# A change to a kernel

A Trainium2 kernel in raw Bass. Each change is traced through the code before it is run; then its result is given, and at the end why.

## The kernel

This version passes the check below. Parts that the changes do not touch are left out, as marked.

~~~python
import concourse.bass as bass
from concourse import mybir
from contextlib import ExitStack
def audio_tower_kernel(nc, x, Wq, bq, Wk, bk, Wv, bv, Wp, bp, W_in, W_out, out):
    F32, F32R = mybir.dt.float32, mybir.dt.float32r
    ALU = mybir.AluOpType
    ACT = mybir.ActivationFunctionType
    AX = mybir.AxisListType
    NBATCH, ROWS, D = x.shape
    SEGMENT, DILATION = 128, 2
    SEGTOK = SEGMENT // DILATION
    NTOK = -(-ROWS // SEGMENT) * SEGTOK
    P = 128
    NT = NTOK // P
    LAST = (ROWS - (NT - 1) * P * DILATION + DILATION - 1) // DILATION
    HD = 16
    HEADS = D // HD
    CH = D // 2
    GH = CH // HD
    NODES = W_in.shape[0]
    XD = D + NODES
    LEAVES = 32
    PAIRS = NBATCH // 2
    BANK = 512
    PAD = 256
    SCALE = float(D) ** -0.5
    EPS = 1e-5
    TREE_STEPS = 11
    A0 = 128
    B0 = D - A0
    SETUP_LOADS = 22
    STEPS_AT_END = 5.0
    ctx = ExitStack()
    with ctx:
        def sb(name, shape, dt=F32):
            return ctx.enter_context(nc.sbuf_tensor(name, shape, dt))
        def sem(name):
            return ctx.enter_context(nc.semaphore(name))
        ident = sb("ident", [P, P])
        head_mask = sb("head_mask", [CH, CH])
        w_nat = sb("w_nat", [CH, 3, 2, 2 * A0])
        w_hi = sb("w_hi", [P, 2, 3 * D], F32R)
        w_lo = sb("w_lo", [P, 2, 3 * D], F32R)
        wp_nat = sb("wp_nat", [CH, 2, D])
        wp_ext = sb("wp_ext", [CH, 2, XD])
        w_in = sb("w_in", [NODES, D])
        w_in_sum = sb("w_in_sum", [NODES, 1])
        w_in_mean = sb("w_in_mean", [NODES, 1])
        w_in_c = sb("w_in_c", [NODES, D])
        router = sb("router", [CH, 2, NODES])
        bq_raw = sb("bq_raw", [64, D])
        bq_round = sb("bq_round", [64, D], F32R)
        bq_split = sb("bq_split", [64, D], F32R)
        ones_r = sb("ones_r", [64, P], F32R)
        bk_col = sb("bk_col", [CH, 2])
        bv_col = sb("bv_col", [CH, 2])
        bp_col = sb("bp_col", [CH, 2])
        bp_row = sb("bp_row", [1, XD])
        head_share = sb("head_share", [1, CH])
        bv_diag = sb("bv_diag", [CH, 2, CH])
        m_const = sb("m_const", [CH, 2, XD])
        w_out_raw = sb("w_out_raw", [P, D])
        w_out_round = sb("w_out_round", [P, D], F32R)
        w_out_split = sb("w_out_split", [P, D], F32R)
        minus_half = sb("minus_half", [P, NT])
        x_tok = [sb(f"x_tok{i}", [P, NT, XD + 1]) for i in range(2)]
        x_ch = sb("x_ch", [CH, 2, NT, P + NODES])
        s_max = sb("s_max", [P, NT])
        seg_p = sb("seg_p", [P, NT, SEGTOK])
        seg_pt = sb("seg_pt", [P, NT, P])
# ... lines 71 to 83 left out
        k_sum = sb("k_sum", [CH, 2])
# ... lines 85 to 109 left out
        psum = ctx.enter_context(nc.psum_tensor("psum", [P, 8 * BANK], F32))
        def bank(b, n=1):
            return psum[:, b * BANK:(b + n) * BANK]
        def tiles_in(b, width):
            return bank(b, 2).rearrange("p (t c) -> p t c", c=PAD)[:, 0:NT, 0:width]
# ... lines 115 to 118 left out
        SW = P + NODES
# ... lines 120 to 126 left out
        q_ch_ps = [bank(3 + c) for c in range(2)]
        mix_ps = bank(5)[0:CH, 0:2 * XD].rearrange("p (g c) -> p g c", c=XD)
        out_ps = tiles_in(1, XD)
        const_built, tiles_cleared = sem("const_built"), sem("tiles_cleared")
        weights_loaded, w_transposed, wp_transposed = sem("weights_loaded"), sem("w_transposed"), sem("wp_transposed")
        setup_dve, router_ready = sem("setup_dve"), sem("router_ready")
        router_t_done, wp_router_done, bp_router_done = sem("router_t_done"), sem("wp_router_done"), sem("bp_router_done")
        m_const_done, const_ready = sem("m_const_done"), sem("const_ready")
        x_loaded = [sem("x_loaded0"), sem("x_loaded1")]
        x_ch_done, x_ch_copied = sem("x_ch_done"), sem("x_ch_copied")
        s_done, s_max_done, x_router_copied, s_shifted = sem("s_done"), sem("s_max_done"), sem("x_router_copied"), sem("s_shifted")
        seg_exp_done, seg_pt_done, seg_pt_copied = sem("seg_exp_done"), sem("seg_pt_done"), sem("seg_pt_copied")
# ... lines 139 to 152 left out
        gelu_done, coef_high_done, coef_done = sem("gelu_done"), sem("coef_high_done"), sem("coef_done")
# ... lines 154 to 157 left out
        def wait(eng, semaphore, count):
            if not (isinstance(count, int) and count <= 0):
                eng.wait_ge(semaphore, count)
        def wait_first(eng, semaphore, count):
            eng.wait_ge(semaphore, count)
            eng.nop().then_inc(wait_passed, 1)
        def schedule(eng, slot, looped=PAIRS - 1):
            slot(None, None, (0, 0), None)
            slot(None, (0, 0), (0, 1), None)
            slot((0, 0), (0, 1), (1, 0), None)
            slot((0, 1), (1, 0), (1, 1), None)
            with eng.Fori(1, looped) as j:
                slot((j, 0), (j, 1), (j + 1, 0), j - 1)
                slot((j, 1), (j + 1, 0), (j + 1, 1), None)
            for j in range(looped, PAIRS - 1):
                slot((j, 0), (j, 1), (j + 1, 0), j - 1)
                slot((j, 1), (j + 1, 0), (j + 1, 1), None)
            last = PAIRS - 1
            slot((last, 0), (last, 1), None, last - 1)
            slot((last, 1), None, None, None)
            slot(None, None, None, last)
        def number(batch):
            return 2 * batch[0] + batch[1]
# ... lines 181 to 183 left out
        block = ctx.enter_context(nc.Block())
        @block.sync
        def _(sp):
            for m, w in enumerate((Wq, Wv, Wk)):
                rows = w.rearrange("(h o) i -> o h i", h=2)
                sp.dma_start(w_nat[:, m, :, 0:D], rows).then_inc(weights_loaded, 16)
                sp.dma_start(w_nat[:, m, :, D:2 * A0], rows[:, :, A0:D]).then_inc(weights_loaded, 16)
            sp.dma_start(wp_nat[:, :, :], Wp.rearrange("(h o) i -> o h i", h=2)).then_inc(weights_loaded, 16)
            sp.dma_start(w_in[:, :], W_in).then_inc(weights_loaded, 16)
            for col, b in ((bk_col, bk), (bv_col, bv), (bp_col, bp)):
                sp.dma_start(col[:, :], b.rearrange("(g c) -> c g", g=2),
                             allow_slow_non_contiguous=True).then_inc(weights_loaded, 16)
            sp.dma_start(bp_row[0:1, 0:D], bp.rearrange("(a c) -> a c", a=1)).then_inc(weights_loaded, 16)
            sp.wait_ge(tiles_cleared, 4)
            for part in (0, 32):
                sp.dma_start(bq_raw[part:part + 1, :], bq.rearrange("(a c) -> a c", a=1)).then_inc(weights_loaded, 16)
            first = NODES // 2
            for s in range(4):
                at = s * LEAVES
                sp.dma_start(w_out_raw[at:at + NODES - 1, :], W_out[1:NODES, :]).then_inc(weights_loaded, 16)
                sp.dma_start(w_out_raw[at + NODES - 1:at + NODES - 1 + NODES - first, :],
                             W_out[NODES - 1:NODES, :].to_broadcast([NODES - first, D])).then_inc(weights_loaded, 16)
            def load_x(batch):
                j, p = batch
                rows = x[bass.ds(number(batch), 1), :, :].rearrange("a r c -> (a r) c")
                whole = rows[0:(NT - 1) * P * DILATION, :].rearrange("(t q s) c -> q t s c", q=P, s=DILATION)
                sp.dma_start(x_tok[p][:, 0:NT - 1, 0:D], whole[:, :, 0, :]).then_inc(x_loaded[p], 16)
                rest = rows[(NT - 1) * P * DILATION:ROWS, :].rearrange("(q s) c -> q s c", s=DILATION)
                sp.dma_start(x_tok[p][0:LAST, NT - 1, 0:D], rest[:, 0, :]).then_inc(x_loaded[p], 16)
            load_x((0, 0))
            load_x((0, 1))
            def store(pair):
                sp.wait_ge(result_done, pair + 1)
                dst = out[bass.ds(2 * pair, 2), :, :].rearrange("a (t q) c -> q (a t) c", q=P)
                sp.dma_start(dst, result[:, :, :]).then_inc(stored, 16)
            def slot(b, n, m, pair):
                if n is not None and not (isinstance(n[0], int) and n[0] + 1 >= PAIRS):
                    sp.wait_ge(h_done, number(n) + 1)
                    load_x((n[0] + 1, n[1]))
                if pair is not None:
                    store(pair)
            schedule(sp, slot, looped=PAIRS - 2)
            sp.wait_ge(stored, 16 * PAIRS)
        @block.gpsimd
        def _(pool):
            nc.gpsimd.memset(x_tok[0][:, :, :], 0.0).then_inc(tiles_cleared, 1)
            nc.gpsimd.memset(x_tok[1][:, :, :], 0.0).then_inc(tiles_cleared, 1)
            nc.gpsimd.memset(bq_raw[:, :], 0.0).then_inc(tiles_cleared, 1)
            nc.gpsimd.memset(w_out_raw[:, :], 0.0).then_inc(tiles_cleared, 1)
            nc.gpsimd.memset(ident[:, :], 0.0).then_inc(const_built, 1)
            nc.gpsimd.memset(head_mask[:, :], float(HD) ** -0.5).then_inc(const_built, 1)
            pool.wait_ge(const_built, 2)
            nc.gpsimd.affine_select(out=ident[:, :], in_=ident[:, :], compare_op=ALU.not_equal, fill=1.0,
                                    base=0, pattern=[[-1, P]], channel_multiplier=1).then_inc(const_built, 1)
            heads = head_mask[:, :].rearrange("p (g c) -> p g c", c=HD)
            nc.gpsimd.affine_select(out=heads, in_=heads, compare_op=ALU.is_ge, fill=0.0, base=0,
                                    pattern=[[-HD, GH], [0, HD]], channel_multiplier=1).then_inc(const_built, 1)
            pool.wait_ge(const_built, 4)
            nc.gpsimd.affine_select(out=heads, in_=heads, compare_op=ALU.is_ge, fill=0.0, base=HD - 1,
                                    pattern=[[HD, GH], [0, HD]], channel_multiplier=-1).then_inc(const_built, 1)
            nc.gpsimd.memset(ones_r[:, :].bitcast(F32), 1.0).then_inc(const_built, 1)
            nc.gpsimd.memset(head_share[:, :], 1.0 / HEADS).then_inc(const_built, 1)
            nc.gpsimd.memset(minus_half[:, :], -0.5).then_inc(const_built, 1)
            nc.gpsimd.memset(coef[:, :, :], 0.0).then_inc(const_built, 1)
            nc.gpsimd.memset(seg_pt[:, :, :], 0.0).then_inc(const_built, 1)
            pool.wait_ge(const_built, 10)
            pool.wait_ge(x_loaded[0], 32)
            for i in range(2):
                nc.gpsimd.memset(x_tok[i][:, :, XD:XD + 1], 1.0).then_inc(const_built, 1)
            HALF = NODES // 2
            flat_logits = logits[:, :, :, :].rearrange("p b t n -> p (b t) n")
            def step(pair, k, instruction):
                instruction.then_inc(tree_step, 1)
                wait_first(pool, tree_step, TREE_STEPS * pair + k if isinstance(pair, int) else pair * TREE_STEPS + k)
            def twice(a):
                return a.unsqueeze(3).to_broadcast([P, 2 * NT, a.shape[2], 2])
# ... lines 260 to 282 left out
            def slot(b, n, m, pair):
                if pair is not None:
                    tree_paths(pair)
                if pair is not None:
                    tree_coefficients(pair)
                if n is not None:
                    wait_first(pool, moments1_done, NT * (number(n) + 1))
                    nc.gpsimd.tensor_scalar(var1[:, :], moments1[:, :, 1], EPS, None, ALU.add).then_inc(var1_done, 1)
                    pool.wait_ge(var1_done, number(n) + 1)
                    nc.gpsimd.tensor_tensor(rstd1[:, :], var1[:, :], minus_half[:, :], ALU.pow).then_inc(rstd1_done, 1)
                if pair is not None:
                    split_coefficients(pair)
                if b is not None:
                    pool.wait_ge(q_rsum_done, number(b) + 1)
                    wait(pool, q_ch_done, 2 * number(b))
                    by_head = q_norm[:, :, :].rearrange("p t (h c) -> p t h c", c=HD)
                    nc.gpsimd.tensor_tensor(by_head, q_exp[:, :, :].rearrange("p t (h c) -> p t h c", c=HD),
                                            q_rsum[:, :, :].unsqueeze(3).to_broadcast([P, NT, HEADS, HD]),
                                            ALU.mult).then_inc(q_norm_done, 1)
                if n is not None:
                    pool.wait_ge(y_high_done, number(n) + 1)
                    high = y_split[:, :, 0:D]
                    nc.gpsimd.tensor_tensor(y_split[:, :, D:2 * A0].bitcast(F32R), y[:, :, A0:D],
                                            high[:, :, A0:D], ALU.subtract).then_inc(y_split_done, 1)
                    nc.gpsimd.tensor_tensor(y_split[:, :, 2 * A0:3 * P].bitcast(F32R), y[:, :, 0:A0],
                                            high[:, :, 0:A0], ALU.subtract).then_inc(y_split_done, 1)
                if b is not None:
                    wait_first(pool, moments2_done, NT * (number(b) + 1))
                    nc.gpsimd.tensor_scalar(var2[:, :], moments2[:, :, 1], EPS, None, ALU.add).then_inc(var2_done, 1)
                    pool.wait_ge(var2_done, number(b) + 1)
                    nc.gpsimd.tensor_tensor(rstd2[:, :], var2[:, :], minus_half[:, :], ALU.pow).then_inc(rstd2_done, 1)
                    pool.wait_ge(rstd2_done, number(b) + 1)
                    wait(pool, gelu_done, b[0])
                    nc.gpsimd.tensor_tensor(logits[:, b[1], :, :], h2_ext[:, b[1], :, D:XD],
                                            rstd2[:, :].unsqueeze(2).to_broadcast([P, NT, NODES]),
                                            ALU.mult).then_inc(logits_done, 1)
            schedule(pool, slot)
        @block.scalar
        def _(act):
            def slot(b, n, m, pair):
                if b is not None:
                    for c in range(3):
                        act.wait_ge(yt_done, 3 * number(b) + c + 1)
                        nc.scalar.activation(yt[:, c, :], yt_ps[c][:, 0:NT * P], ACT.Copy).then_inc(yt_copied, 1)
                if m is not None:
                    for c in range(2):
                        act.wait_ge(x_ch_done, 2 * number(m) + c + 1)
                        nc.scalar.activation(x_ch[:, c, :, 0:P],
                                             x_ch_ps[c][0:CH, 0:NT * P].rearrange("p (t c) -> p t c", c=P),
                                             ACT.Copy).then_inc(x_ch_copied, 1)
                if n is not None:
                    act.wait_ge(seg_rz_done, number(n) + 1)
                    for t in range(NT):
                        nc.scalar.activation(h_ext[n[1]][:, t, :], h_ps[:, t, 0:XD], ACT.Copy,
                                             scale=seg_rz[:, t:t + 1]).then_inc(h_copied, 1)
                if pair is not None:
                    act.wait_ge(logits_done, 2 * pair + 2)
                    wait(act, coef_done, pair)
                    nc.scalar.activation(gelu[:, :, :], logits[:, :, :, :].rearrange("p b t n -> p (b t) n"),
                                         ACT.Gelu).then_inc(gelu_done, 1)
                if b is not None:
                    act.wait_ge(k_shift_done, number(b) + 1)
                    for g in range(2):
                        nc.scalar.activation(k_exp[:, g, :], k_ps[g][0:CH, 0:NT * P], ACT.Exp,
# ... lines 347 to 376 left out
        def _(dve):
            steps = [0]
            def step(instruction):
                steps[0] += 1
                instruction.then_inc(setup_dve, 1)
                dve.wait_ge(setup_dve, steps[0])
            dve.wait_ge(weights_loaded, 16 * SETUP_LOADS)
            step(nc.vector.tensor_reduce(w_in_sum[:, :], w_in[:, :], AX.X, ALU.add))
            step(nc.vector.tensor_scalar(w_in_mean[:, :], w_in_sum[:, :], 1.0 / D, None, ALU.mult))
            nc.vector.tensor_scalar(w_in_c[:, :], w_in[:, :], w_in_mean[:, 0:1], None, ALU.subtract).then_inc(router_ready, 1)
            w_ps = bank(0, 3).rearrange("p (m c) -> p m c", c=BANK)[:, :, 0:2 * D].rearrange("p m (a o) -> p a m o", a=2)
            dve.wait_ge(w_transposed, 1)
            for a in range(2):
                nc_hi = w_hi[:, a, :].rearrange("p (m o) -> p m o", m=3)
                step(nc.vector.tensor_copy(nc_hi, w_ps[:, a]))
                step(nc.vector.tensor_tensor(w_lo[:, a, :].rearrange("p (m o) -> p m o", m=3), w_ps[:, a],
                                             nc_hi.bitcast(F32), ALU.subtract))
            dve.wait_ge(wp_transposed, 1)
            step(nc.vector.tensor_copy(wp_ext[:, :, 0:D], bank(3)[0:CH, 0:2 * D].rearrange("p (g c) -> p g c", g=2)))
            step(nc.vector.tensor_copy(bq_round[:, :], bq_raw[:, :]))
            step(nc.vector.tensor_copy(bq_split[0:32, :], bq_round[0:32, :].bitcast(F32)))
            step(nc.vector.tensor_tensor(bq_split[32:64, :], bq_raw[32:64, :], bq_round[32:64, :].bitcast(F32), ALU.subtract))
            step(nc.vector.tensor_copy(w_out_round[:, :], w_out_raw[:, :]))
            step(nc.vector.tensor_copy(w_out_split[0:64, :], w_out_round[0:64, :].bitcast(F32)))
            step(nc.vector.tensor_tensor(w_out_split[64:P, :], w_out_raw[64:P, :], w_out_round[64:P, :].bitcast(F32), ALU.subtract))
            dve.wait_ge(router_t_done, 1)
            router_ps = bank(4)[0:CH, 0:2 * NODES].rearrange("p (g n) -> p g n", g=2)
            nc.vector.tensor_copy(router[:, :, :], router_ps).then_inc(router_ready, 1)
            step(nc.vector.tensor_copy(x_ch[:, :, :, P:P + NODES],
                                       router_ps.unsqueeze(2).to_broadcast([CH, 2, NT, NODES])))
            dve.wait_ge(wp_router_done, 1)
            step(nc.vector.tensor_copy(wp_ext[:, :, D:XD], bank(5)[0:CH, 0:2 * NODES].rearrange("p (g n) -> p g n", g=2)))
            dve.wait_ge(bp_router_done, 1)
            step(nc.vector.tensor_copy(bp_row[0:1, D:XD], bank(6)[0:1, 0:NODES]))
            for g in range(2):
                step(nc.vector.tensor_scalar(bv_diag[:, g, :], head_mask[:, :], bv_col[:, g:g + 1], None, ALU.mult))
            nc.vector.tensor_copy(k_sum[:, :], bk_col[:, :]).then_inc(router_ready, 1)
            dve.wait_ge(m_const_done, 1)
            step(nc.vector.tensor_copy(m_const[:, :, :], bank(7)[0:CH, 0:2 * XD].rearrange("p (g c) -> p g c", g=2)))
            nc.vector.nop().then_inc(const_ready, 1)
            def by_head(a):
                return a.rearrange("p t (h c) -> p t h c", c=HD)
            def seg_half(s):
                return slice(s * SEGTOK, (s + 1) * SEGTOK)
            def moments(source, stats, stats_done, result_, result_done_, count):
                for t in range(NT):
                    nc.vector.bn_stats(stats[:, t, :], source[:, t, 0:D]).then_inc(stats_done, 1)
                wait_first(dve, stats_done, NT * count)
                for t in range(NT):
                    nc.vector.bn_aggr(result_[:, t, :], stats[:, t, :]).then_inc(result_done_, 1)
            def slot(b, n, m, pair):
# ... lines 428 to 477 left out
                if m is not None:
# ... lines 479 to 484 left out
                    for s in range(2):
                        h = seg_half(s)
                        nc.vector.tensor_tensor(seg_p[h, :, :], s_ps[h, :, h],
                                                s_max[h, :].unsqueeze(2).to_broadcast([SEGTOK, NT, SEGTOK]),
                                                ALU.subtract).then_inc(s_shifted, 1)
                if m is not None:
                    dve.wait_ge(seg_pt_done, nm + 1)
                    dve.wait_ge(x_router_copied, nm + 1)
                    for s in range(2):
                        h = seg_half(s)
                        nc.vector.tensor_copy(seg_pt[h, :, h], seg_pt_ps[:, :, h]).then_inc(seg_pt_copied, 1)
                if pair is not None:
                    dve.wait_ge(ffn_done, pair + 1)
# ... lines 498 to 500 left out
                if b is not None:
                    dve.wait_ge(out_done, NT * (nb + 1))
                    wait(dve, logits_done, nb - 1)
                    wait(dve, result_done, b[0])
                    nc.vector.tensor_tensor(h2_ext[:, b[1], :, :], out_ps, h_ext[b[1]][:, :, :], ALU.add).then_inc(h2_done, 1)
                    dve.wait_ge(h2_done, nb + 1)
                    moments(h2_ext[:, b[1]], stats2, stats2_done, moments2, moments2_done, nb + 1)
            schedule(dve, slot)
        @block.tensor
        def _(pe):
            pe.wait_ge(weights_loaded, 16 * SETUP_LOADS)
            pe.wait_ge(const_built, 12)
            for m in range(3):
                for a in range(2):
                    for h in range(2):
                        at = a * D + h * CH
                        last = nc.tensor.transpose(bank(m)[:, at:at + CH], w_nat[:, m, h, a * A0:(a + 1) * A0], ident[0:CH, 0:CH])
            last.then_inc(w_transposed, 1)
            for e in range(2):
                for h in range(2):
                    at = e * D + h * CH
                    last = nc.tensor.transpose(bank(3)[0:CH, at:at + CH], wp_nat[:, h, e * CH:(e + 1) * CH], ident[0:CH, 0:CH])
            last.then_inc(wp_transposed, 1)
            pe.wait_ge(router_ready, 1)
            for g in range(2):
                last = nc.tensor.transpose(bank(4)[0:CH, g * NODES:(g + 1) * NODES], w_in_c[:, g * CH:(g + 1) * CH],
                                           ident[0:NODES, 0:NODES])
            last.then_inc(router_t_done, 1)
            pe.wait_ge(router_ready, 2)
            for e in range(2):
                for h in range(2):
                    last = nc.tensor.matmul(bank(5)[0:CH, e * NODES:(e + 1) * NODES], wp_nat[:, h, e * CH:(e + 1) * CH],
                                            router[:, h, :], start=(h == 0), stop=(h == 1))
            last.then_inc(wp_router_done, 1)
            for h in range(2):
                last = nc.tensor.matmul(bank(6)[0:1, 0:NODES], bp_col[:, h:h + 1], router[:, h, :], start=(h == 0), stop=(h == 1))
            last.then_inc(bp_router_done, 1)
            pe.wait_ge(router_ready, 3)
            for g in range(2):
                o = bank(7)[0:CH, g * XD:(g + 1) * XD]
                nc.tensor.matmul(o, bv_diag[:, g, :], wp_ext[:, g, :], start=True, stop=False)
                last = nc.tensor.matmul(o, head_share[0:1, :], bp_row[0:1, :], start=False, stop=True)
            last.then_inc(m_const_done, 1)
            pe.wait_ge(const_ready, 1)
            HIGH_A, B_CHUNK, LOW_A = range(3)
            passes = [(HIGH_A, w_hi, 0), (HIGH_A, w_lo, 0), (LOW_A, w_hi, 0), (B_CHUNK, w_hi, 1), (B_CHUNK, w_lo, 1)]
            def transposes(out_, tiles, width):
                for t, tile in enumerate(tiles):
                    last_ = nc.tensor.transpose(out_[0:width, t * P:(t + 1) * P], tile, ident[:, :])
                return last_
            def slot(b, n, m, pair):
# ... lines 552 to 560 left out
                def queries_and_values(t):
                    for i, (c, w, a) in enumerate(passes):
                        last_ = nc.tensor.matmul(qv_ps[:, t, 0:2 * D], yt[:, c, t * P:(t + 1) * P], w[:, a, 0:2 * D],
                                                 start=(i == 0), stop=(i == len(passes) - 1))
                        if i == 0:
                            nc.tensor.matmul(qv_ps[:, t, 0:D], ones_r[:, :], bq_split[:, :],
                                             start=False, stop=False, skip_group_check=True)
                    last_.then_inc(qv_done, 1)
                def scores(t):
                    for c in range(2):
                        last_ = nc.tensor.matmul(s_ps[:, t, :], x_ch[:, c, t, 0:P], x_ch[:, c, t, :],
                                                 start=(c == 0), stop=(c == 1))
                    last_.then_inc(s_done, 1)
                def query_transposes(g):
                    transposes(q_ch_ps[g], [q_norm[:, t, g * CH:(g + 1) * CH] for t in range(NT)], CH).then_inc(q_ch_done, 1)
                def mixed(t):
                    for g in range(2):
                        last_ = nc.tensor.matmul(out_ps[:, t, :], q_ch[:, g, t * P:(t + 1) * P], mix[:, g, :],
                                                 start=(g == 0), stop=(g == 1))
                    last_.then_inc(out_done, 1)
                if b is not None:
                    pe.wait_ge(y_split_done, 2 * (nb + 1))
                    for c in range(3):
                        if c == 2 and b[1] == 1:
                            wait(pe, result_done, b[0])
                        transposes(yt_ps[c], [y_split[:, t, c * P:(c + 1) * P] for t in range(NT)], P).then_inc(yt_done, 1)
                if m is not None:
                    pe.wait_ge(x_loaded[m[1]], 32 * (m[0] + 1))
                    for c in range(2):
                        transposes(x_ch_ps[c], [x_tok[m[1]][:, t, c * CH:(c + 1) * CH] for t in range(NT)], CH).then_inc(x_ch_done, 1)
                if n is not None:
                    pe.wait_ge(seg_pt_copied, 2 * (nn + 1))
                    wait(pe, h2_done, nn - 1)
                    for t in range(NT):
                        last_ = nc.tensor.matmul(h_ps[:, t, :], seg_pt[:, t, :], x_tok[n[1]][:, t, :], start=True, stop=True)
                    last_.then_inc(h_done, 1)
                if b is not None:
                    pe.wait_ge(yt_copied, 3 * (nb + 1))
                    keys(0)
                    keys(1)
                    if m is not None:
                        pe.wait_ge(x_ch_copied, 2 * (nm + 1))
                    for t in range(NT):
                        queries_and_values(t)
                if m is not None:
                    pe.wait_ge(x_ch_copied, 2 * (nm + 1))
                    if pair is not None:
                        scores(0)
                if b is not None:
                    pe.wait_ge(k_exp_done, 2 * (nb + 1))
                    for t in range(NT):
                        for g in range(2):
# ... lines 613 to 642 left out
                if b is not None:
                    pe.wait_ge(q_ch_copied, 2 * (nb + 1))
                    pe.wait_ge(mix_ready, 2 * (nb + 1))
                    if n is not None:
                        pe.wait_ge(h_copied, NT * (nn + 1))
                    mixed(0)
                    mixed(1)
                if m is not None:
                    wait_first(pe, seg_exp_done, nm + 1)
                    for t in range(NT):
                        last_ = nc.tensor.transpose(seg_pt_ps[:, t, :], seg_p[:, t, :], ident[:, :])
                    last_.then_inc(seg_pt_done, 1)
                if pair is not None:
                    pe.wait_ge(coef_t_copied, 2 * pair + 2)
                    if b is not None:
                        pe.wait_ge(mix_ready, 2 * (nb + 1))
                    for t in range(2 * NT):
                        last_ = nc.tensor.matmul(ffn_ps[:, t, :], coef_t[:, t // NT, t % NT * P:(t % NT + 1) * P], w_out_split[:, :],
                                                 start=True, stop=True)
                    last_.then_inc(ffn_done, 1)
                if b is not None:
                    mixed(2)
            schedule(pe, slot)
    return nc
_INS = ["x", "L0_attn_Wq", "L0_attn_bq", "L0_attn_Wk", "L0_attn_bk", "L0_attn_Wv", "L0_attn_bv", "L0_attn_Wp",
        "L0_attn_bp", "L0_ffn_weights_in", "L0_ffn_weights_out"]
def kernel(**inputs):
# ... lines 670 to 675 left out
    for name in _INS:
        a = _np.ascontiguousarray(inputs[name])
        arrays[f"in_{name}_dram"] = a
        args.append(nc.dram_tensor(f"in_{name}_dram", a.shape, _mybir.dt.from_np(a.dtype), kind="ExternalInput").ap())
    batches, rows, width = inputs["x"].shape
    tokens = -(-rows // 128) * 64
    args.append(nc.dram_tensor("out_0_dram", (batches, tokens, width), _mybir.dt.float32, kind="ExternalOutput").ap())
# ... lines 683 to 686 left out
~~~

## The check

Each version is built for the chip and then run in the instruction-level simulator with its race detector on. The run must end, and the outputs must be finite and agree with the reference within bounds. A version can fail by a data race, a semaphore race, a deadlock, NaN or inf, wrong values, a read of memory that it has not written, or a refusal by the build. The simulator fills memory that was never written with NaN and refuses most reads of bytes that still belong to an earlier tile.

## Change 1, to the kernel above

~~~diff
--- before.py
+++ after.py
@@ -28,7 +28,7 @@
     TREE_STEPS = 11
     A0 = 128
     B0 = D - A0
-    SETUP_LOADS = 22
+    CONSTANTS = 11
     STEPS_AT_END = 5.0
     ctx = ExitStack()
     with ctx:
@@ -127,11 +127,19 @@
         q_ch_ps = [bank(3 + c) for c in range(2)]
         mix_ps = bank(5)[0:CH, 0:2 * XD].rearrange("p (g c) -> p g c", c=XD)
         out_ps = tiles_in(1, XD)
-        const_built, tiles_cleared = sem("const_built"), sem("tiles_cleared")
-        weights_loaded, w_transposed, wp_transposed = sem("weights_loaded"), sem("w_transposed"), sem("wp_transposed")
-        setup_dve, router_ready = sem("setup_dve"), sem("router_ready")
-        router_t_done, wp_router_done, bp_router_done = sem("router_t_done"), sem("wp_router_done"), sem("bp_router_done")
-        m_const_done, const_ready = sem("m_const_done"), sem("const_ready")
+        w_ps = bank(3, 3).rearrange("p (m c) -> p m c", c=BANK)[:, :, 0:2 * D].rearrange("p m (a o) -> p a m o", a=2)
+        wp_ps = bank(2)[0:CH, 0:2 * D].rearrange("p (g c) -> p g c", g=2)
+        router_ps = bank(0)[0:CH, 0:2 * NODES].rearrange("p (g n) -> p g n", g=2)
+        wp_router_ps = bank(1)[0:CH, 0:2 * NODES].rearrange("p (g n) -> p g n", g=2)
+        bp_router_ps = bank(1)[0:1, 2 * NODES:3 * NODES]
+        m_const_ps = bank(3)[0:CH, 0:2 * XD].rearrange("p (g c) -> p g c", g=2)
+        ident_built, const_built, tiles_cleared = sem("ident_built"), sem("const_built"), sem("tiles_cleared")
+        w_in_loaded, w_loaded, wp_loaded = sem("w_in_loaded"), sem("w_loaded"), sem("wp_loaded")
+        biases_loaded, w_out_loaded = sem("biases_loaded"), sem("w_out_loaded")
+        w_transposed, wp_transposed, router_transposed = sem("w_transposed"), sem("wp_transposed"), sem("router_transposed")
+        w_in_centred, router_ready, w_high_done = sem("w_in_centred"), sem("router_ready"), sem("w_high_done")
+        wp_router_done, setup_dve = sem("wp_router_done"), sem("setup_dve")
+        wp_ready, m_const_done, const_ready = sem("wp_ready"), sem("m_const_done"), sem("const_ready")
         x_loaded = [sem("x_loaded0"), sem("x_loaded1")]
         x_ch_done, x_ch_copied = sem("x_ch_done"), sem("x_ch_copied")
         s_done, s_max_done, x_router_copied, s_shifted = sem("s_done"), sem("s_max_done"), sem("x_router_copied"), sem("s_shifted")
@@ -166,7 +174,9 @@
             slot(None, (0, 0), (0, 1), None)
             slot((0, 0), (0, 1), (1, 0), None)
             slot((0, 1), (1, 0), (1, 1), None)
-            with eng.Fori(1, looped) as j:
+            slot((1, 0), (1, 1), (2, 0), 0)
+            slot((1, 1), (2, 0), (2, 1), None)
+            with eng.Fori(2, looped) as j:
                 slot((j, 0), (j, 1), (j + 1, 0), j - 1)
                 slot((j, 1), (j + 1, 0), (j + 1, 1), None)
             for j in range(looped, PAIRS - 1):
@@ -184,25 +194,6 @@
         block = ctx.enter_context(nc.Block())
         @block.sync
         def _(sp):
-            for m, w in enumerate((Wq, Wv, Wk)):
-                rows = w.rearrange("(h o) i -> o h i", h=2)
-                sp.dma_start(w_nat[:, m, :, 0:D], rows).then_inc(weights_loaded, 16)
-                sp.dma_start(w_nat[:, m, :, D:2 * A0], rows[:, :, A0:D]).then_inc(weights_loaded, 16)
-            sp.dma_start(wp_nat[:, :, :], Wp.rearrange("(h o) i -> o h i", h=2)).then_inc(weights_loaded, 16)
-            sp.dma_start(w_in[:, :], W_in).then_inc(weights_loaded, 16)
-            for col, b in ((bk_col, bk), (bv_col, bv), (bp_col, bp)):
-                sp.dma_start(col[:, :], b.rearrange("(g c) -> c g", g=2),
-                             allow_slow_non_contiguous=True).then_inc(weights_loaded, 16)
-            sp.dma_start(bp_row[0:1, 0:D], bp.rearrange("(a c) -> a c", a=1)).then_inc(weights_loaded, 16)
-            sp.wait_ge(tiles_cleared, 4)
-            for part in (0, 32):
-                sp.dma_start(bq_raw[part:part + 1, :], bq.rearrange("(a c) -> a c", a=1)).then_inc(weights_loaded, 16)
-            first = NODES // 2
-            for s in range(4):
-                at = s * LEAVES
-                sp.dma_start(w_out_raw[at:at + NODES - 1, :], W_out[1:NODES, :]).then_inc(weights_loaded, 16)
-                sp.dma_start(w_out_raw[at + NODES - 1:at + NODES - 1 + NODES - first, :],
-                             W_out[NODES - 1:NODES, :].to_broadcast([NODES - first, D])).then_inc(weights_loaded, 16)
             def load_x(batch):
                 j, p = batch
                 rows = x[bass.ds(number(batch), 1), :, :].rearrange("a r c -> (a r) c")
@@ -210,8 +201,24 @@
                 sp.dma_start(x_tok[p][:, 0:NT - 1, 0:D], whole[:, :, 0, :]).then_inc(x_loaded[p], 16)
                 rest = rows[(NT - 1) * P * DILATION:ROWS, :].rearrange("(q s) c -> q s c", s=DILATION)
                 sp.dma_start(x_tok[p][0:LAST, NT - 1, 0:D], rest[:, 0, :]).then_inc(x_loaded[p], 16)
+            sp.dma_start(w_in[:, :], W_in).then_inc(w_in_loaded, 16)
+            sp.wait_ge(tiles_cleared, 2)
             load_x((0, 0))
+            sp.dma_start(wp_nat[:, :, :], Wp.rearrange("(h o) i -> o h i", h=2)).then_inc(wp_loaded, 16)
+            for col, b in ((bp_col, bp), (bv_col, bv), (bk_col, bk)):
+                sp.dma_start(col[:, :], b.rearrange("(g c) -> c g", g=2),
+                             allow_slow_non_contiguous=True).then_inc(biases_loaded, 16)
+            sp.dma_start(bp_row[0:1, 0:D], bp.rearrange("(a c) -> a c", a=1)).then_inc(biases_loaded, 16)
             load_x((0, 1))
+            sp.wait_ge(tiles_cleared, 4)
+            for part in (0, 32):
+                sp.dma_start(bq_raw[part:part + 1, :], bq.rearrange("(a c) -> a c", a=1)).then_inc(biases_loaded, 16)
+            first = NODES // 2
+            for s in range(4):
+                at = s * LEAVES
+                sp.dma_start(w_out_raw[at:at + NODES - 1, :], W_out[1:NODES, :]).then_inc(w_out_loaded, 16)
+                sp.dma_start(w_out_raw[at + NODES - 1:at + NODES - 1 + NODES - first, :],
+                             W_out[NODES - 1:NODES, :].to_broadcast([NODES - first, D])).then_inc(w_out_loaded, 16)
             def store(pair):
                 sp.wait_ge(result_done, pair + 1)
                 dst = out[bass.ds(2 * pair, 2), :, :].rearrange("a (t q) c -> q (a t) c", q=P)
@@ -226,30 +233,29 @@
             sp.wait_ge(stored, 16 * PAIRS)
         @block.gpsimd
         def _(pool):
-            nc.gpsimd.memset(x_tok[0][:, :, :], 0.0).then_inc(tiles_cleared, 1)
-            nc.gpsimd.memset(x_tok[1][:, :, :], 0.0).then_inc(tiles_cleared, 1)
-            nc.gpsimd.memset(bq_raw[:, :], 0.0).then_inc(tiles_cleared, 1)
-            nc.gpsimd.memset(w_out_raw[:, :], 0.0).then_inc(tiles_cleared, 1)
+            for i in range(2):
+                nc.gpsimd.memset(x_tok[i][:, NT - 1, 0:D], 0.0).then_inc(tiles_cleared, 1)
             nc.gpsimd.memset(ident[:, :], 0.0).then_inc(const_built, 1)
             nc.gpsimd.memset(head_mask[:, :], float(HD) ** -0.5).then_inc(const_built, 1)
             pool.wait_ge(const_built, 2)
             nc.gpsimd.affine_select(out=ident[:, :], in_=ident[:, :], compare_op=ALU.not_equal, fill=1.0,
-                                    base=0, pattern=[[-1, P]], channel_multiplier=1).then_inc(const_built, 1)
+                                    base=0, pattern=[[-1, P]], channel_multiplier=1).then_inc(ident_built, 1)
+            nc.gpsimd.memset(bq_raw[:, :], 0.0).then_inc(tiles_cleared, 1)
+            nc.gpsimd.memset(w_out_raw[:, :], 0.0).then_inc(tiles_cleared, 1)
             heads = head_mask[:, :].rearrange("p (g c) -> p g c", c=HD)
             nc.gpsimd.affine_select(out=heads, in_=heads, compare_op=ALU.is_ge, fill=0.0, base=0,
                                     pattern=[[-HD, GH], [0, HD]], channel_multiplier=1).then_inc(const_built, 1)
-            pool.wait_ge(const_built, 4)
+            pool.wait_ge(const_built, 3)
             nc.gpsimd.affine_select(out=heads, in_=heads, compare_op=ALU.is_ge, fill=0.0, base=HD - 1,
                                     pattern=[[HD, GH], [0, HD]], channel_multiplier=-1).then_inc(const_built, 1)
+            nc.gpsimd.memset(seg_pt[:, :, :], 0.0).then_inc(const_built, 1)
+            for i in range(2):
+                nc.gpsimd.memset(x_tok[i][:, :, XD:XD + 1], 1.0).then_inc(const_built, 1)
             nc.gpsimd.memset(ones_r[:, :].bitcast(F32), 1.0).then_inc(const_built, 1)
             nc.gpsimd.memset(head_share[:, :], 1.0 / HEADS).then_inc(const_built, 1)
             nc.gpsimd.memset(minus_half[:, :], -0.5).then_inc(const_built, 1)
             nc.gpsimd.memset(coef[:, :, :], 0.0).then_inc(const_built, 1)
-            nc.gpsimd.memset(seg_pt[:, :, :], 0.0).then_inc(const_built, 1)
-            pool.wait_ge(const_built, 10)
-            pool.wait_ge(x_loaded[0], 32)
-            for i in range(2):
-                nc.gpsimd.memset(x_tok[i][:, :, XD:XD + 1], 1.0).then_inc(const_built, 1)
+            pool.wait_ge(const_built, CONSTANTS)
             HALF = NODES // 2
             flat_logits = logits[:, :, :, :].rearrange("p b t n -> p (b t) n")
             def step(pair, k, instruction):
@@ -319,6 +325,10 @@
             schedule(pool, slot)
         @block.scalar
         def _(act):
+            for i, w in enumerate((Wq, Wv, Wk)):
+                rows = w.rearrange("(h o) i -> o h i", h=2)
+                act.dma_start(w_nat[:, i, :, 0:D], rows).then_inc(w_loaded, 16)
+                act.dma_start(w_nat[:, i, :, D:2 * A0], rows[:, :, A0:D]).then_inc(w_loaded, 16)
             def slot(b, n, m, pair):
                 if b is not None:
                     for c in range(3):
@@ -330,6 +340,11 @@
                         nc.scalar.activation(x_ch[:, c, :, 0:P],
                                              x_ch_ps[c][0:CH, 0:NT * P].rearrange("p (t c) -> p t c", c=P),
                                              ACT.Copy).then_inc(x_ch_copied, 1)
+                if n is None and m is not None:
+                    act.wait_ge(w_transposed, 1)
+                    for a in range(2):
+                        nc.scalar.activation(w_hi[:, a, :].rearrange("p (m o) -> p m o", m=3), w_ps[:, a],
+                                             ACT.Copy).then_inc(w_high_done, 1)
                 if n is not None:
                     act.wait_ge(seg_rz_done, number(n) + 1)
                     for t in range(NT):
@@ -337,7 +352,6 @@
                                              scale=seg_rz[:, t:t + 1]).then_inc(h_copied, 1)
                 if pair is not None:
                     act.wait_ge(logits_done, 2 * pair + 2)
-                    wait(act, coef_done, pair)
                     nc.scalar.activation(gelu[:, :, :], logits[:, :, :, :].rearrange("p b t n -> p (b t) n"),
                                          ACT.Gelu).then_inc(gelu_done, 1)
                 if b is not None:
@@ -380,40 +394,41 @@
                 steps[0] += 1
                 instruction.then_inc(setup_dve, 1)
                 dve.wait_ge(setup_dve, steps[0])
-            dve.wait_ge(weights_loaded, 16 * SETUP_LOADS)
+            dve.wait_ge(w_in_loaded, 16)
             step(nc.vector.tensor_reduce(w_in_sum[:, :], w_in[:, :], AX.X, ALU.add))
             step(nc.vector.tensor_scalar(w_in_mean[:, :], w_in_sum[:, :], 1.0 / D, None, ALU.mult))
-            nc.vector.tensor_scalar(w_in_c[:, :], w_in[:, :], w_in_mean[:, 0:1], None, ALU.subtract).then_inc(router_ready, 1)
-            w_ps = bank(0, 3).rearrange("p (m c) -> p m c", c=BANK)[:, :, 0:2 * D].rearrange("p m (a o) -> p a m o", a=2)
-            dve.wait_ge(w_transposed, 1)
-            for a in range(2):
-                nc_hi = w_hi[:, a, :].rearrange("p (m o) -> p m o", m=3)
-                step(nc.vector.tensor_copy(nc_hi, w_ps[:, a]))
-                step(nc.vector.tensor_tensor(w_lo[:, a, :].rearrange("p (m o) -> p m o", m=3), w_ps[:, a],
-                                             nc_hi.bitcast(F32), ALU.subtract))
-            dve.wait_ge(wp_transposed, 1)
-            step(nc.vector.tensor_copy(wp_ext[:, :, 0:D], bank(3)[0:CH, 0:2 * D].rearrange("p (g c) -> p g c", g=2)))
-            step(nc.vector.tensor_copy(bq_round[:, :], bq_raw[:, :]))
-            step(nc.vector.tensor_copy(bq_split[0:32, :], bq_round[0:32, :].bitcast(F32)))
-            step(nc.vector.tensor_tensor(bq_split[32:64, :], bq_raw[32:64, :], bq_round[32:64, :].bitcast(F32), ALU.subtract))
-            step(nc.vector.tensor_copy(w_out_round[:, :], w_out_raw[:, :]))
-            step(nc.vector.tensor_copy(w_out_split[0:64, :], w_out_round[0:64, :].bitcast(F32)))
-            step(nc.vector.tensor_tensor(w_out_split[64:P, :], w_out_raw[64:P, :], w_out_round[64:P, :].bitcast(F32), ALU.subtract))
-            dve.wait_ge(router_t_done, 1)
-            router_ps = bank(4)[0:CH, 0:2 * NODES].rearrange("p (g n) -> p g n", g=2)
+            nc.vector.tensor_scalar(w_in_c[:, :], w_in[:, :], w_in_mean[:, 0:1], None, ALU.subtract).then_inc(w_in_centred, 1)
+            dve.wait_ge(router_transposed, 1)
+            nc.vector.tensor_copy(x_ch[:, :, :, P:P + NODES],
+                                  router_ps.unsqueeze(2).to_broadcast([CH, 2, NT, NODES])).then_inc(router_ready, 1)
             nc.vector.tensor_copy(router[:, :, :], router_ps).then_inc(router_ready, 1)
-            step(nc.vector.tensor_copy(x_ch[:, :, :, P:P + NODES],
-                                       router_ps.unsqueeze(2).to_broadcast([CH, 2, NT, NODES])))
-            dve.wait_ge(wp_router_done, 1)
-            step(nc.vector.tensor_copy(wp_ext[:, :, D:XD], bank(5)[0:CH, 0:2 * NODES].rearrange("p (g n) -> p g n", g=2)))
-            dve.wait_ge(bp_router_done, 1)
-            step(nc.vector.tensor_copy(bp_row[0:1, D:XD], bank(6)[0:1, 0:NODES]))
-            for g in range(2):
-                step(nc.vector.tensor_scalar(bv_diag[:, g, :], head_mask[:, :], bv_col[:, g:g + 1], None, ALU.mult))
-            nc.vector.tensor_copy(k_sum[:, :], bk_col[:, :]).then_inc(router_ready, 1)
-            dve.wait_ge(m_const_done, 1)
-            step(nc.vector.tensor_copy(m_const[:, :, :], bank(7)[0:CH, 0:2 * XD].rearrange("p (g c) -> p g c", g=2)))
-            nc.vector.nop().then_inc(const_ready, 1)
+            def split_weights():
+                for a in range(2):
+                    dve.wait_ge(w_high_done, 2)
+                    step(nc.vector.tensor_tensor(w_lo[:, a, :].rearrange("p (m o) -> p m o", m=3), w_ps[:, a],
+                                                 w_hi[:, a, :].bitcast(F32).rearrange("p (m o) -> p m o", m=3), ALU.subtract))
+            def extend_projection():
+                dve.wait_ge(wp_transposed, 1)
+                step(nc.vector.tensor_copy(wp_ext[:, :, 0:D], wp_ps))
+                dve.wait_ge(wp_router_done, 1)
+                step(nc.vector.tensor_copy(wp_ext[:, :, D:XD], wp_router_ps))
+                dve.wait_ge(biases_loaded, 16 * 6)
+                step(nc.vector.tensor_copy(bp_row[0:1, D:XD], bp_router_ps))
+                for g in range(2):
+                    step(nc.vector.tensor_scalar(bv_diag[:, g, :], head_mask[:, :], bv_col[:, g:g + 1], None, ALU.mult))
+                nc.vector.nop().then_inc(wp_ready, 1)
+            def finish_constants():
+                step(nc.vector.tensor_copy(bq_round[:, :], bq_raw[:, :]))
+                step(nc.vector.tensor_copy(bq_split[0:32, :], bq_round[0:32, :].bitcast(F32)))
+                step(nc.vector.tensor_tensor(bq_split[32:64, :], bq_raw[32:64, :], bq_round[32:64, :].bitcast(F32), ALU.subtract))
+                dve.wait_ge(m_const_done, 1)
+                step(nc.vector.tensor_copy(m_const[:, :, :], m_const_ps))
+                nc.vector.nop().then_inc(const_ready, 1)
+                dve.wait_ge(w_out_loaded, 16 * 8)
+                step(nc.vector.tensor_copy(w_out_round[:, :], w_out_raw[:, :]))
+                step(nc.vector.tensor_copy(w_out_split[0:64, :], w_out_round[0:64, :].bitcast(F32)))
+                step(nc.vector.tensor_tensor(w_out_split[64:P, :], w_out_raw[64:P, :], w_out_round[64:P, :].bitcast(F32), ALU.subtract))
+                nc.vector.nop().then_inc(const_ready, 1)
             def by_head(a):
                 return a.rearrange("p t (h c) -> p t h c", c=HD)
             def seg_half(s):
@@ -487,6 +502,9 @@
                         nc.vector.tensor_tensor(seg_p[h, :, :], s_ps[h, :, h],
                                                 s_max[h, :].unsqueeze(2).to_broadcast([SEGTOK, NT, SEGTOK]),
                                                 ALU.subtract).then_inc(s_shifted, 1)
+                if n is None and m is not None:
+                    split_weights()
+                    dve.wait_ge(const_built, CONSTANTS)
                 if m is not None:
                     dve.wait_ge(seg_pt_done, nm + 1)
                     dve.wait_ge(x_router_copied, nm + 1)
@@ -505,43 +523,48 @@
                     nc.vector.tensor_tensor(h2_ext[:, b[1], :, :], out_ps, h_ext[b[1]][:, :, :], ALU.add).then_inc(h2_done, 1)
                     dve.wait_ge(h2_done, nb + 1)
                     moments(h2_ext[:, b[1]], stats2, stats2_done, moments2, moments2_done, nb + 1)
+                if n is None and m is not None:
+                    extend_projection()
+                if b is None and n is not None:
+                    finish_constants()
             schedule(dve, slot)
         @block.tensor
         def _(pe):
-            pe.wait_ge(weights_loaded, 16 * SETUP_LOADS)
-            pe.wait_ge(const_built, 12)
-            for m in range(3):
-                for a in range(2):
+            pe.wait_ge(ident_built, 1)
+            pe.wait_ge(w_in_centred, 1)
+            for g in range(2):
+                last = nc.tensor.transpose(router_ps[:, g, :], w_in_c[:, g * CH:(g + 1) * CH], ident[0:NODES, 0:NODES])
+            last.then_inc(router_transposed, 1)
+            def transpose_weights():
+                pe.wait_ge(w_loaded, 16 * 6)
+                for i in range(3):
+                    for a in range(2):
+                        for h in range(2):
+                            last_ = nc.tensor.transpose(w_ps[:, a, i, h * CH:(h + 1) * CH],
+                                                        w_nat[:, i, h, a * A0:(a + 1) * A0], ident[0:CH, 0:CH])
+                last_.then_inc(w_transposed, 1)
+            def project_router():
+                pe.wait_ge(wp_loaded, 16)
+                for e in range(2):
                     for h in range(2):
-                        at = a * D + h * CH
-                        last = nc.tensor.transpose(bank(m)[:, at:at + CH], w_nat[:, m, h, a * A0:(a + 1) * A0], ident[0:CH, 0:CH])
-            last.then_inc(w_transposed, 1)
-            for e in range(2):
+                        last_ = nc.tensor.transpose(wp_ps[:, e, h * CH:(h + 1) * CH], wp_nat[:, h, e * CH:(e + 1) * CH],
+                                                    ident[0:CH, 0:CH])
+                last_.then_inc(wp_transposed, 1)
+                pe.wait_ge(biases_loaded, 16 * 6)
+                pe.wait_ge(router_ready, 2)
+                for e in range(2):
+                    for h in range(2):
+                        nc.tensor.matmul(wp_router_ps[:, e, :], wp_nat[:, h, e * CH:(e + 1) * CH],
+                                         router[:, h, :], start=(h == 0), stop=(h == 1))
                 for h in range(2):
-                    at = e * D + h * CH
-                    last = nc.tensor.transpose(bank(3)[0:CH, at:at + CH], wp_nat[:, h, e * CH:(e + 1) * CH], ident[0:CH, 0:CH])
-            last.then_inc(wp_transposed, 1)
-            pe.wait_ge(router_ready, 1)
-            for g in range(2):
-                last = nc.tensor.transpose(bank(4)[0:CH, g * NODES:(g + 1) * NODES], w_in_c[:, g * CH:(g + 1) * CH],
-                                           ident[0:NODES, 0:NODES])
-            last.then_inc(router_t_done, 1)
-            pe.wait_ge(router_ready, 2)
-            for e in range(2):
-                for h in range(2):
-                    last = nc.tensor.matmul(bank(5)[0:CH, e * NODES:(e + 1) * NODES], wp_nat[:, h, e * CH:(e + 1) * CH],
-                                            router[:, h, :], start=(h == 0), stop=(h == 1))
-            last.then_inc(wp_router_done, 1)
-            for h in range(2):
-                last = nc.tensor.matmul(bank(6)[0:1, 0:NODES], bp_col[:, h:h + 1], router[:, h, :], start=(h == 0), stop=(h == 1))
-            last.then_inc(bp_router_done, 1)
-            pe.wait_ge(router_ready, 3)
-            for g in range(2):
-                o = bank(7)[0:CH, g * XD:(g + 1) * XD]
-                nc.tensor.matmul(o, bv_diag[:, g, :], wp_ext[:, g, :], start=True, stop=False)
-                last = nc.tensor.matmul(o, head_share[0:1, :], bp_row[0:1, :], start=False, stop=True)
-            last.then_inc(m_const_done, 1)
-            pe.wait_ge(const_ready, 1)
+                    last_ = nc.tensor.matmul(bp_router_ps, bp_col[:, h:h + 1], router[:, h, :], start=(h == 0), stop=(h == 1))
+                last_.then_inc(wp_router_done, 1)
+            def mix_biases():
+                pe.wait_ge(wp_ready, 1)
+                for g in range(2):
+                    nc.tensor.matmul(m_const_ps[:, g, :], bv_diag[:, g, :], wp_ext[:, g, :], start=True, stop=False)
+                    last_ = nc.tensor.matmul(m_const_ps[:, g, :], head_share[0:1, :], bp_row[0:1, :], start=False, stop=True)
+                last_.then_inc(m_const_done, 1)
             HIGH_A, B_CHUNK, LOW_A = range(3)
             passes = [(HIGH_A, w_hi, 0), (HIGH_A, w_lo, 0), (LOW_A, w_hi, 0), (B_CHUNK, w_hi, 1), (B_CHUNK, w_lo, 1)]
             def transposes(out_, tiles, width):
@@ -580,6 +603,8 @@
                     last_.then_inc(out_done, 1)
                 if b is not None:
                     pe.wait_ge(y_split_done, 2 * (nb + 1))
+                    if isinstance(b[0], int) and nb == 0:
+                        pe.wait_ge(const_ready, 1)
                     for c in range(3):
                         if c == 2 and b[1] == 1:
                             wait(pe, result_done, b[0])
@@ -588,7 +613,12 @@
                     pe.wait_ge(x_loaded[m[1]], 32 * (m[0] + 1))
                     for c in range(2):
                         transposes(x_ch_ps[c], [x_tok[m[1]][:, t, c * CH:(c + 1) * CH] for t in range(NT)], CH).then_inc(x_ch_done, 1)
+                if n is None and m is not None:
+                    transpose_weights()
                 if n is not None:
+                    if b is None:
+                        pe.wait_ge(const_built, CONSTANTS)
+                        pe.wait_ge(wp_ready, 1)
                     pe.wait_ge(seg_pt_copied, 2 * (nn + 1))
                     wait(pe, h2_done, nn - 1)
                     for t in range(NT):
@@ -603,6 +633,8 @@
                     for t in range(NT):
                         queries_and_values(t)
                 if m is not None:
+                    if n is None:
+                        pe.wait_ge(router_ready, 2)
                     pe.wait_ge(x_ch_copied, 2 * (nm + 1))
                     if pair is not None:
                         scores(0)
@@ -647,6 +679,10 @@
                         pe.wait_ge(h_copied, NT * (nn + 1))
                     mixed(0)
                     mixed(1)
+                if n is None and m is not None:
+                    project_router()
+                if b is None and n is not None:
+                    mix_biases()
                 if m is not None:
                     wait_first(pe, seg_exp_done, nm + 1)
                     for t in range(NT):
@@ -654,6 +690,8 @@
                     last_.then_inc(seg_pt_done, 1)
                 if pair is not None:
                     pe.wait_ge(coef_t_copied, 2 * pair + 2)
+                    if isinstance(pair, int) and pair == 0:
+                        pe.wait_ge(const_ready, 2)
                     if b is not None:
                         pe.wait_ge(mix_ready, 2 * (nb + 1))
                     for t in range(2 * NT):
~~~

### Trace

1. Hunks in order.
- `SETUP_LOADS` becomes `CONSTANTS = 11`.
- PSUM views are named: `w_ps` banks 3-5, `wp_ps` 2, `router_ps` 0, `wp_router_ps`/`bp_router_ps` 1, `m_const_ps` 3. Semaphores are split.
- `schedule` peels j=1; `Fori` starts at 2.
- SP loads are reordered over `w_in_loaded`, `wp_loaded`, `biases_loaded`, `w_out_loaded`, `x_loaded`.
- Pool clears only `x_tok[i][:, NT-1, 0:D]` and reorders its constants.
- ACT issues the Wq/Wv/Wk loads and writes `w_hi`; `wait(act, coef_done, pair)` goes.
- DVE setup becomes `split_weights`, `extend_projection`, `finish_constants`; the `k_sum` copy goes.
- PE setup becomes `transpose_weights`, `project_router`, `mix_biases`, with new waits.

2. Is 11 reachable? `const_built` gets ident memset 1, head_mask 2, first select on heads 3, second 4, seg_pt 5, ones columns 6 and 7, ones_r 8, head_share 9, minus_half 10, coef 11. The ident select increments `ident_built`. The second heads select waits for 3, which includes the first one. Total is exactly 11.

3. Are the DMA counts exact? `biases_loaded`: three columns, bp_row, two bq rows = 6, waited as 96. `w_out_loaded`: 4 x 2 = 8, waited as 128. `w_loaded`: 3 x 2 = 6, waited as 96. `wp_loaded` and `w_in_loaded` are one each, waited at 16. Every wait asks for the full total, so no partial mix of DMA increments can meet one. `tiles_cleared` is 2 after the x tiles and 4 after bq_raw and w_out_raw; all four come from Pool in order, ahead of the loads concerned.

4. Does the smaller clear leave `x_tok` bytes unwritten? Columns 0:D of tiles 0..NT-2 come from the full DMA. Tile NT-1 is zeroed, then loaded for `0:LAST`. Columns D:XD were zero before; now their writer is the router copy signalled by `x_router_copied`, whose body is left out. DVE waits `x_router_copied >= nm+1` before incrementing `seg_pt_copied`, and PE waits `seg_pt_copied` before the h matmul reads the full row. Column XD is set by counts 6 and 7, and PE waits for 11 before the first h matmul. The x_ch transposes read only 0:D.

5. Can Pool's late constants race users? `seg_pt` is written by DVE in slot 0 after `dve.wait_ge(const_built, CONSTANTS)`. `head_mask` is read in `extend_projection`, after that wait. `head_share` and `ones_r` are read by PE after its slot 1 wait. `minus_half` and `coef` are behind Pool's own wait. `ident` is behind `ident_built`.

6. Slot 0 on PE: router transposes (bank 0), x_ch transposes, `transpose_weights` (3-5), scores after `router_ready >= 2`, `project_router` (2, then 1), then seg transposes after `seg_exp_done`. ACT copies x_ch, waits `w_transposed`, writes `w_hi` twice. DVE does its score work, then waits `w_high_done >= 2` and writes `w_lo`. The ACT source and destination are both three dims plus partition-legal reads of PSUM with a 4-byte SBUF output. The full count of 2 also keeps ACT and DVE from reading 3-5 together.

7. Is there a cycle? The w loads on ACT precede all its waits. `router_ready` needs only w_in and the router transpose. PE's `biases_loaded` needs SP, which waits only for `tiles_cleared`, and Pool waits on nobody there. DVE reaches `wp_ready` after `seg_pt_done` and `wp_router_done`, both issued by PE in slot 0. PE's `wp_ready` wait is in slot 1. `mix_biases` precedes the slot 1 seg transposes, and DVE waits `m_const_done` only at the end of slot 1. PE wants `const_ready` 1 in slot 2 and 2 in the slot with pair 0. SP's w_out loads precede its `h_done` waits. No cycle appears.

8. Are banks reused safely? `m_const_ps` overwrites bank 3 after `wp_ready`, which follows both DVE reads of `w_ps` and, through `w_high_done`, ACT's. Bank 3 is read under `m_const_done`; PE's next b work waits `const_ready` 1. Banks 1 and 2 are read before `wp_ready`, and h matmuls wait for it. In bank 1 the bp group starts after the wp groups are complete; the Trainium skill's PSUM page says the first matmul's flag clears written bits, not data, so finished sums survive.

9. Do the left-out views `x_ch_ps`, `s_ps`, `seg_pt_ps` collide with banks 0-5 in slots 0 and 1? Their declarations are left out. The printed lines give hints: `h_ps` is live while `mixed` waits `h_copied`, which fits banks 1-2, and `x_ch_ps` is live beside three `yt_ps` banks and h. The weight transposes directly follow x_ch transposes, which fits x_ch in 6-7. Nothing printed shows an overlap, though this remains unconfirmed.

10. Does the removed `coef_done` wait expose `gelu`? ACT writes gelu for pair q after `logits_done >= 2q+2`, from batch (q,1). Pool issues `tree_paths(q-1)`, `tree_coefficients(q-1)` and `split_coefficients(q-1)` in the slot where b=(q,0), one slot earlier. The PSUM page calls this engine's queue strict FIFO, but the GPSIMD page warns that cores are not mutually held. Each instruction's completion counts all eight cores, and each core runs its shares in order, so completion of the later logits instruction implies the earlier reads on every core are over. The tree bodies are partly left out; this holds if Pool is gelu's reader.

11. What about the removed `k_sum` copy? It ran once, with bk. `k_sum`, used for every batch, cannot depend on a one-time seed: were it accumulated into, batches after the first would carry earlier sums. So each batch's writer must overwrite it; that line is left out. The copy's `router_ready` increment went with the old wait for 3, and the new waits ask for 2, which the two router copies supply.

12. The peel: slots become (1,0),(1,1),(2,0),pair 0 and (1,1),(2,0),(2,1). Then j starts at 2 with pair j-1 = 1, so pair 0 is done once; a middle trip j=3 handles pair 2; the tail is unchanged. The conditions for one-time work (`n is None and m is not None`; `b is None and n is not None`) match only slots 0 and 1, since the final slot has m and n both None. `setup_dve` steps are therefore emitted once, outside the loop. The shape of x is not printed; the peel needs at least three pairs, and SP's bound PAIRS-2 wants five for a non-empty range from 2.

13. `w_lo`, `bq_split`, `m_const` reach PE or DVE before use: each is a waited `step` ahead of the first `const_ready` nop. `w_out_split` is ahead of the second, and the first ffn matmul waits for 2. `router` and x_ch's router columns are behind `router_ready` 2; ACT's x_ch writes cover 0:P, disjoint from P:SW.

14. Weighing: counts, order and initialisation all close. The riskiest new access is the mid-pipeline reuse of banks 1-5, closed where printed by `pe.wait_ge(wp_ready, 1)` and `pe.wait_ge(const_ready, 1)`. The residue is the unprinted bank map and the number of pairs. The forecast is a pass.

Verdict before the run: it passes the check (chance of passing: 79 in 100).

### Result

The version passed the check.

## Why change 1 passed

A near version failed with a data race:

~~~text
RaceCondition: Single-core race (core 0)
WRITE(seg_pt) without proper synchronization with prior op WRITE(seg_pt) which is Pool instruction #15, but this WRITE is only synchronized with Pool instructions through #12.
Prior Instruction I-169 :  PL Memset out=[dt.float32@seg_pt_set:[[384, 128], [1, 384]]] mode=Const constant=0  update:S[const_built]++1
Current Instruction I-952 : DVE TensorCopy wait:S[x_router_copied]>=1 out=[dt.float32@seg_pt_set:[[384, 64], [128, 3], [1, 64]]] in=[dt.float32@psum_set:[[4096, 64], [128, 3], [1, 64]]]  update:S[seg_pt_copied]++1
~~~

From that version to this one:

~~~diff
--- before.py
+++ after.py
@@ -415,5 +415,4 @@
                 dve.wait_ge(biases_loaded, 16 * 6)
                 step(nc.vector.tensor_copy(bp_row[0:1, D:XD], bp_router_ps))
-                dve.wait_ge(const_built, CONSTANTS)
                 for g in range(2):
                     step(nc.vector.tensor_scalar(bv_diag[:, g, :], head_mask[:, :], bv_col[:, g:g + 1], None, ALU.mult))
@@ -506,4 +505,5 @@
                 if n is None and m is not None:
                     split_weights()
+                    dve.wait_ge(const_built, CONSTANTS)
                 if m is not None:
                     dve.wait_ge(seg_pt_done, nm + 1)
~~~

The place most easily broken is the first write of `seg_pt` by DVE. The change issues `nc.gpsimd.memset(seg_pt[:, :, :], 0.0)` somewhat earlier than before, but still among the Pool constants that follow `ident_built`, and DVE no longer waits for all setup before its first slot. The copy `nc.vector.tensor_copy(seg_pt[h, :, h], seg_pt_ps[:, :, h])` in that slot overwrites part of the same tile. Its neighbours `dve.wait_ge(seg_pt_done, nm + 1)` and `dve.wait_ge(x_router_copied, nm + 1)` do not cover the memset.

`dve.wait_ge(const_built, CONSTANTS)`, placed right after `split_weights()`, does. `const_built` reaches 11 only when all eleven increments have arrived, the `seg_pt` one included.

In the near version that wait stood inside `extend_projection()`, which DVE issues at the end of the same slot, after the copy. It still protected the `head_mask` read, but not `seg_pt`. The message names this pair: I-169, the Pool memset (Pool #15), and I-952, the DVE copy, ordered only through Pool #12. Moving the wait earlier in DVE's program covers both tiles.

The rule, from the code and the message, is that, on the waiting engine, a semaphore wait protects only what follows it. On a chip (not run), a late memset would likely zero copied blocks.

The trace in hindsight. The forecast was right. Step 5 decided it: "`seg_pt` is written by DVE in slot 0 after `dve.wait_ge(const_built, CONSTANTS)`", with step 2's count of eleven behind it. Step 14 ranked bank reuse as the riskiest access, while the near run broke at `seg_pt`. Steps 4 (writer of columns D:XD), 9 (bank map), 10 (tree bodies) and 11 (`k_sum` writer) rested on left-out lines, and step 9 inferred its banks from hints. The pass settles these in the simulator, along with step 12's doubt about the number of pairs; it settles nothing about the chip.

To carry over. When a whole-setup wait is split and setup work is moved into the pipeline, find the first write as well as the first read of every memset tile on each engine, and check that the wait stands ahead of it in that engine's program.
